# A change to a kernel

A Trainium2 kernel in raw Bass. Each change is traced through the code before it is run; then its result is given, and at the end why.

## The inputs

The reference program's inputs, by name, type and shape:

~~~text
L0_attn_x: float32 [1, 2048, 128]
L0_attn_W_disp: float32 [128, 256]
L0_attn_W_val: float32 [128, 128]
L0_attn_rel_pos_emb: float32 [64, 16]
L0_attn_W_strain: float32 [16, 16]
L0_attn_W_pos: float32 [16, 16]
L0_attn_W_bond: float32 [16, 1]
L0_attn_W_dmg: float32 [16, 16]
L0_attn_b_dmg: float32 [16]
L0_attn_W_dmg_out: float32 [16, 1]
L0_attn_b_dmg_out: float32 [1]
L0_attn_W_cproj: float32 [128, 128]
L0_ffn_m1: float32 [128, 64]
L0_ffn_m2: float32 [64, 8, 64]
L0_ffn_mb: float32 [8, 64]
L0_ffn_w1: float32 [128, 8, 64]
L0_ffn_w2: float32 [64, 8, 128]
L0_ffn_b2: float32 [128]
L1_attn_in_proj_w: float32 [512, 128]
L1_attn_out_proj_w: float32 [128, 256]
L1_attn_conv_w_f: float32 [256, 4]
L1_attn_conv_b_f: float32 [256]
L1_attn_x_proj_w_f: float32 [40, 256]
L1_attn_dt_proj_w_f: float32 [256, 8]
L1_attn_dt_proj_b_f: float32 [256]
L1_attn_A_log_f: float32 [256, 16]
L1_attn_D_f: float32 [256]
L1_attn_conv_w_r: float32 [256, 4]
L1_attn_conv_b_r: float32 [256]
L1_attn_x_proj_w_r: float32 [40, 256]
L1_attn_dt_proj_w_r: float32 [256, 8]
L1_attn_dt_proj_b_r: float32 [256]
L1_attn_A_log_r: float32 [256, 16]
L1_attn_D_r: float32 [256]
L1_ffn_Wg: float32 [128, 128]
L1_ffn_bg: float32 [128]
L1_ffn_We: float32 [8, 128, 128]
L1_ffn_be: float32 [8, 128]
L2_attn_in_proj_w: float32 [384, 128]
L2_attn_in_proj_b: float32 [384]
L2_attn_out_proj_w: float32 [128, 128]
L2_attn_out_proj_b: float32 [128]
L2_attn_Qp_w: float32 [64, 128]
L2_attn_Qp_b: float32 [64]
L2_attn_Kp_w: float32 [64, 128]
L2_attn_Kp_b: float32 [64]
L2_attn_Vp_w: float32 [128, 128]
L2_attn_Vp_b: float32 [128]
L2_attn_lam: float32 []
L2_attn_ff1_w: float32 [512, 128]
L2_attn_ff1_b: float32 [512]
L2_attn_ff2_w: float32 [128, 512]
L2_attn_ff2_b: float32 [128]
L2_attn_ln1_g: float32 [128]
L2_attn_ln1_b: float32 [128]
L2_attn_ln2_g: float32 [128]
L2_attn_ln2_b: float32 [128]
L2_ffn_w1_w: float32 [512, 128]
L2_ffn_w1_s: float32 [512]
L2_ffn_w2_w: float32 [512, 128]
L2_ffn_w2_s: float32 [512]
L2_ffn_h1_w: float32 [512, 512]
L2_ffn_h1_s: float32 [512]
L2_ffn_h2_w: float32 [512, 512]
L2_ffn_h2_s: float32 [512]
L2_ffn_w3_w: float32 [128, 512]
L2_ffn_w3_s: float32 [128]
L3_attn_w_qkv: float32 [384, 128]
L3_attn_w_o: float32 [128, 128]
L3_ffn_w_gate: int32 [384, 128]
L3_ffn_w_up: int32 [384, 128]
L3_ffn_w_down: int32 [128, 384]
~~~

## The kernel

This version passes the check below. Parts that the changes do not touch are left out, as marked.

~~~python
from contextlib import ExitStack
import concourse.bass as bass
from concourse import mybir
P = 128
T = 2048
TB = T // P
C = 128
CH = 512
NCH = T // CH
F32 = mybir.dt.float32
BF16 = mybir.dt.bfloat16
I32 = mybir.dt.int32
# ... lines 13 to 16 left out
class Steps:
    def __init__(self, eng, sem):
        self.eng, self.sem, self.n, self.base = eng, sem, 0, 0
    def __call__(self, ins):
        self.n += 1
        ins.then_inc(self.sem, 1)
# ... lines 23 to 32 left out
    def sb(self, name, shape, dt=F32):
        return self.ctx.enter_context(self.nc.sbuf_tensor(f"{self.tag}_{name}", shape, dt))
    def sem(self, name):
        return self.ctx.enter_context(self.nc.semaphore(f"{self.tag}_{name}"))
# ... lines 37 to 62 left out
def layernorm_transpose(nc, g, tag, load=None, src=None, affine=None, natural=None, transposed=True):
    src = g.X if src is None else src
    with ExitStack() as ctx:
# ... lines 66 to 78 left out
        with nc.Block() as block:
# ... lines 80 to 85 left out
            def _(dve):
                step = Steps(dve, steps)
                for b in range(TB):
                    last = dve.bn_stats(st[:, b, :], src[:, b, :])
# ... lines 90 to 103 left out
                for b in range(0, TB, 2):
                    ins = dve.tensor_scalar(xn[:, b, :], src[:, b, :], mv[:, b, 0:1], rs[:, b:b + 1], ALU.subtract, ALU.mult)
                    if plain:
                        ins.then_inc(norm_ready, 1)
                if not plain:
                    step(ins)
                    dve.wait_ge(norm_act, TB // 2)
                    step(dve.tensor_tensor(xn[:, :, :], xn[:, :, :], affine[0].unsqueeze(1).broadcast_to([P, TB, C]), ALU.mult))
                    dve.tensor_tensor(xn[:, :, :], xn[:, :, :], affine[1].unsqueeze(1).broadcast_to([P, TB, C]), ALU.add).then_inc(norm_ready, TB // 2)
                for q in range(1, NCH if transposed else 1, 2):
                    dve.wait_ge(tr_ready, q + 1)
                    dve.tensor_copy(g.hT[:, q * CH:(q + 1) * CH], g.ps[:, q * CH:(q + 1) * CH]).then_inc(ht_ready, 1)
            @block.scalar
            def _(act):
                act.wait_ge(var_ready, 1)
                act.activation(sd[:, :], ve[:, :], ACT.Sqrt).then_inc(std_ready, 1)
                act.wait_ge(scale_ready, 1)
                for b in range(1, TB, 2):
                    act.activation(xn[:, b, :], src[:, b, :], ACT.Identity, bias=nm[:, b:b + 1], scale=rs[:, b:b + 1]).then_inc(norm_act, 1)
                for q in range(0, NCH if transposed else 0, 2):
                    act.wait_ge(tr_ready, q + 1)
                    act.copy(g.hT[:, q * CH:(q + 1) * CH], g.ps[:, q * CH:(q + 1) * CH]).then_inc(ht_ready, 1)
            @block.tensor
            def _(pe):
                for b in range(TB if transposed else 0):
                    pe.wait_ge(norm_ready if b % 2 == 0 or affine is not None else norm_act, b // 2 + 1 if affine is None else TB // 2)
                    last = pe.transpose(g.ps[:, b * P:(b + 1) * P], xn[:, b, :], g.ident[:, :])
                    if b % 4 == 3:
                        last.then_inc(tr_ready, 1)
def bond_attention(nc, g, I):
    NH, HS, BD, W = 16, 8, 16, 64
    HH = P // BD
    PAD = W
    UB = 2 * W
    NPH = 2 * NCH
    GPP = W // 16
    TPG = 8
# ... lines 141 to 153 stand in the diff
        wc = r.sb("wc", [C, C])
        pos = r.sb("pos", [P, W])
        bd = r.sb("bd", [P, 1])
        hb = r.sb("half_bdo", [P, 1])
        V = r.sb("val", [P, TB, NH, HS + 1])
        VS = r.sb("val_shifted", [P, TB, NH, HS + 1])
        zero = r.sb("zero", [P, HH * UB])
        band = nc.dram_tensor("l0a_band", [2, 4, P, UB * HH], F32, kind="Internal").ap()
        band_zeroed = r.sem("band_zeroed")
        with ExitStack() as ctx2:
            r2 = Room(nc, ctx2, "l0w")
            wd = r2.sb("wd", [C, 2 * P])
            wdT = r2.sb("wdT", [P, 2, C])
            wrep = r2.sb("wrep", [P, 2, BD])
            wblk = r2.sb("wblk", [P, 2, P])
            wpos = r2.sb("wpos", [BD, BD])
            wposr = r2.sb("wposr", [BD, HH, BD])
            relT = r2.sb("relT", [BD, W])
            wo = r2.sb("wo", [P, 2])
            bm = r2.sb("bm", [P, HH])
            bdo = r2.sb("bdo", [P, 1])
            def load(sp, s):
                n = 0
                def ld(dst, src):
                    nonlocal n
                    n += 1
                    sp.dma_start(dst, src, allow_slow_non_contiguous=True).then_inc(s, 16)
                ld(wd[:, :], I["L0_attn_W_disp"])
                ld(wv[:, :], I["L0_attn_W_val"])
                ld(wc[:, :], I["L0_attn_W_cproj"])
                ld(wpos[:, :], I["L0_attn_W_pos"])
                ld(relT[:, :], I["L0_attn_rel_pos_embT"])
                def each_head(dst, src):
                    ld(dst, src.unsqueeze(0).broadcast_to([HH, *src.shape]))
# ... lines 188 to 191 left out
                each_head(bd[:, :], I["L0_attn_b_dmg"].rearrange("(a b) -> a b", b=1))
                ld(bdo[:, :], I["L0_attn_b_dmg_out"].rearrange("(a b) -> a b", b=1).broadcast_to([P, 1]))
                return n
            sel, zr = r2.sem("mask_steps"), r2.sem("zeroed")
            with nc.Block() as block:
                @block.vector
                def _(dve):
                    dve.memset(zero[:, :], 0.0).then_inc(zr, 1)
                    dve.memset(wbs[:, :, :, :], 0.0)
                    dve.memset(A[:, :, :, 0:PAD], 0.0)
# ... lines 202 to 222 left out
            with nc.Block() as block:
                @block.tensor
                def _(pe):
                    for hf in range(2):
                        mm = pe.transpose(g.ps[:, hf * P:(hf + 1) * P], wd[:, hf * P:(hf + 1) * P], g.ident[:, :])
# ... lines 228 to 232 left out
                    for hf in range(2):
                        for k in range(2):
                            n = 2 * hf + k
                            mm = pe.matmul(g.ps[:, CH + n * P:CH + (n + 1) * P], wdT[:, hf, :], wblk[:, k, :], start=True, stop=True)
                    mm.then_inc(comb, 1)
                @block.vector
                def _(dve):
                    for k in range(2):
                        dve.tensor_tensor(wblk[:, k, :].rearrange("p (h c) -> p h c", c=BD),
                                          wrep[:, k, :].unsqueeze(1).broadcast_to([P, HH, BD]),
                                          bm[:, :].unsqueeze(2).broadcast_to([P, HH, BD]), ALU.mult)
                    dve.tensor_copy(wposr[:, :, :], wpos[:, :].unsqueeze(1).broadcast_to([BD, HH, BD])).then_inc(built, 1)
                    dve.wait_ge(tr_ps, 1)
                    dve.tensor_copy(wdT[:, :, :].rearrange("p h c -> p (h c)"), g.ps[:, 0:2 * P]).then_inc(tr_sb, 1)
                    for k in range(2):
                        for n in range(4):
                            dve.tensor_scalar(wbs[:, k, n, 8 * n:8 * n + 8], bm[:, :], wo[:, k:k + 1], None, ALU.mult)
                    dve.tensor_scalar(hb[:, :], bdo[:, :], 0.5, None, ALU.mult)
                    dve.wait_ge(pos_ps, 1)
                    dve.tensor_copy(pos[:, :], g.ps[:, 2 * CH:2 * CH + W])
                    dve.wait_ge(comb, 1)
                    dve.tensor_copy(wc4[:, :, :, :].rearrange("c a b m -> c (a b m)"), g.ps[:, CH:2 * CH])
        dd = r.sb("diff_dve", [P, ND, 4, CH])
        dp = r.sb("diff_pool", [P, NP_, 4, CH])
        th = r.sb("tanh", [P, 2, CH])
        L = r.sb("logits", [P, 2 * GPP, CH])
        E = r.sb("exps", [P, 4, W, HH])
        mx = r.sb("maxima", [P, 4, HH])
        bn = r.sb("band_rows", [P, 4, UB, HH])
        bt = r.sb("band_transposed", [P, NBT, 4, P])
        O = r.sb("o", [P, 4, C])
        OT = r.sb("oT", [C, CH])
        rs = r.sb("inverse_sums", [P, 4, HH])
# ... lines 266 to 272 stand in the diff
        written, loaded = r.sem("band_written"), [r.sem("band_loaded%d" % b) for b in range(4)]
        v_ps, inv, o_done = r.sem("values_in_psum"), r.sem("sums_inverted"), r.sem("o_done")
        ot_ps, ot_sb, y_ps, x_done = r.sem("oT_in_psum"), r.sem("oT_copied"), r.sem("y_in_psum"), r.sem("x_added")
        AQ, LB, BU = 4, 4, 8
        uses = {}
        def use(*key):
            return uses.setdefault(key, len(uses))
# ... lines 280 to 286 stand in the diff
            dg, rest = divmod(rest, TPG)
            k, n = divmod(rest, 4)
            return p, p // 2, p % 2, dg, k, n
        def window(s):
            p, q, hf, dg, k, n = place(s)
            first = A[:, hf, k, q * CH + 16 * dg + n + 1:q * CH + 16 * dg + n + 2]
            return bass.AP(first.tensor, first.offset, [list(first.ap[0]), [4, 4], [1, CH]])
        with nc.Block() as block:
            @block.tensor
            def _(pe):
                def claim(*key):
                    u = use(*key)
                    if u >= len(RING):
                        pe.wait_ge(emptied, u - len(RING) + 1)
                    return bank(RING[u % len(RING)])
                def a_rows(q, hf, k):
                    out = claim("a", q, hf, k)
                    pe.matmul(out, wc4[:, hf, k, :], g.hT[:, q * CH:(q + 1) * CH], start=True, stop=True).then_inc(filled, 1)
                def values_rows(q, shifted):
                    out = claim("v", q, shifted)
                    for b in range(4):
                        t0 = (4 * q + b) * P - (W if shifted else 0)
                        o = out[:, b * P:(b + 1) * P]
                        if t0 < 0:
                            mm = pe.matmul(o[W:P, :], g.hT[:, 0:W], wv[:, :], start=True, stop=True)
                        else:
                            mm = pe.matmul(o, g.hT[:, t0:t0 + P], wv[:, :], start=True, stop=True)
                    mm.then_inc(filled, 1)
                def logits_transpose(p, b):
                    out = claim("l", p, b)
                    pe.wait_ge(logit_done, GPP * (p + 1))
                    for dg in range(GPP):
                        mm = pe.transpose(out[:, dg * P:(dg + 1) * P], L[:, p % 2 * GPP + dg, b * P:(b + 1) * P], g.ident[:, :])
                    mm.then_inc(filled, 1)
                def band_transpose(p, i):
                    b, hq = divmod(i, 2)
# ... lines 323 to 327 left out
                def values(p, i):
                    q, hf = divmod(p, 2)
                    b, hq = divmod(i, 2)
                    pe.wait_ge(emptied, use("b", p, i) + 1)
                    if i == 0 and p > 0:
                        pe.wait_ge(o_done, p)
                        if hf == 0:
                            pe.wait_ge(x_done, q)
                    for h in range(4):
                        col = (b * HH + 4 * hq + h) * (HS + 1)
                        for s in range(2):
                            v = VS if s == 0 else V
                            mm = pe.matmul(g.ps[s * W:(s + 1) * W, VB * CH + col:VB * CH + col + HS + 1],
                                           bt[:, i % NBT, h, s * W:(s + 1) * W], v[:, 4 * q + b, hf * HH + 4 * hq + h, :],
# ... lines 342 to 354 left out
                def tail(w, off):
                    q, hf = divmod(w, 2)
                    if w >= 2 and off < 4:
                        band_transpose(w - 2, 4 + off)
                    if w >= 2 and 1 <= off <= 8:
                        values(w - 2, off - 1)
                    if 1 <= w <= NPH and 5 <= off <= 8:
                        logits_transpose(w - 1, off - 5)
                    if w >= 2 and off == 14 and hf == 1:
                        o_transpose(q - 1)
                    if w < NPH and off == 15 and hf == 1 and q + 1 < NCH:
                        for n in range(AQ):
                            a_rows(q + 1, n // 2, n % 2)
                    if w < NPH and off == 17 and hf == 0:
                        values_rows(q, 0)
                        values_rows(q, 1)
                    if w >= 2 and off == 20 and hf == 1:
                        project(q - 1)
                    if 1 <= w <= NPH and off >= 28:
                        band_transpose(w - 1, off - 28)
                for n in range(AQ):
                    a_rows(0, n // 2, n % 2)
                for s in range(NT):
                    p, q, hf, dg, k, n = place(s)
                    ge, _, _ = slot(s)
                    pe.wait_ge(gelu_done, s + 1)
                    if n == 0 and s >= TPG:
                        pe.wait_ge(tanh_done if k == 0 else logit_done, s // TPG)
                    for c in range(4):
                        mm = pe.matmul(g.ps[32 * c:32 * c + 32, (2 + k) * CH:(3 + k) * CH], wbs[:, k, n, :], ge[:, c, :],
                                       start=(n == 0), stop=(n == 3))
                    mm.then_inc(reduced, 1)
                    tail(p, s % TPP)
                for w in range(NPH, NPH + 2):
                    for off in range(TPP):
                        tail(w, off)
            @block.vector
            def _(dve):
                def a_copy(q, hf, k):
                    u = use("a", q, hf, k)
                    dve.wait_ge(filled, u + 1)
                    dve.tensor_copy(A[:, hf, k, PAD + q * CH:PAD + (q + 1) * CH], bank(RING[u % len(RING)])).then_inc(emptied, 1)
                def values_copy(q, shifted):
                    u = use("v", q, shifted)
                    dve.wait_ge(filled, u + 1)
                    src = bank(RING[u % len(RING)]).rearrange("p (b h e) -> p b h e", b=4, e=HS)
                    if shifted and q == 0:
                        dve.tensor_copy(VS[:, 1:4, :, 0:HS], src[:, 1:4, :, :])
                        dve.tensor_copy(VS[W:P, 0, :, 0:HS], src[W:P, 0, :, :]).then_inc(emptied, 1)
                    else:
                        dve.tensor_copy((VS if shifted else V)[:, 4 * q:4 * q + 4, :, 0:HS], src).then_inc(emptied, 1)
# ... lines 406 to 422 stand in the diff
                        dve.wait_ge(filled, use("l", p - 2, LB - 1) + 1)
                    dve.wait_ge(tanh_done, gi + 1)
                    dve.wait_ge(reduced, TPG * (gi + 1))
                    dve.scalar_tensor_tensor(L[:, gi % (2 * GPP), :], th[:, gi % 2, :], -5.0, bank(3), ALU.mult,
                                             ALU.add).then_inc(logit_done, 1)
                def subtract_max(p, b):
                    u = use("l", p, b)
                    dve.wait_ge(filled, u + 1)
                    if b == 0 and p >= 1:
                        dve.wait_ge(written, 32 * p)
                    raw_l = bank(RING[u % len(RING)]).rearrange("p (d h) -> p d h", h=HH)
                    if p // 2 == 0 and b == 0:
                        dve.tensor_copy(E[:, 0, :, :], raw_l).then_inc(raw, 1)
                        dve.wait_ge(masked, p + 1)
                        raw_l = E[:, 0, :, :]
                    dve.tensor_reduce(mx[:, b, :], raw_l.rearrange("p d h -> p h d"), AX, ALU.max).then_inc(maxd, 1)
                    dve.wait_ge(maxd, LB * p + b + 1)
                    dve.tensor_tensor(E[:, b, :, :], raw_l, mx[:, b, :].unsqueeze(1).broadcast_to([P, W, HH]),
                                      ALU.subtract).then_inc(emptied, 1)
                def band_copy(p, i):
                    u = use("b", p, i)
                    dve.wait_ge(filled, u + 1)
                    if BU * p + i >= NBT:
                        dve.wait_ge(v_ps, BU * p + i - NBT + 1)
                    dve.tensor_copy(bt[:, i % NBT, :, :].rearrange("p h t -> p (h t)"), bank(RING[u % len(RING)])).then_inc(emptied, 1)
                def normalise(p):
                    q, hf = divmod(p, 2)
                    dve.wait_ge(v_ps, BU * (p + 1))
                    if hf == 0 and q:
                        dve.wait_ge(ot_ps, q)
                    vp = g.ps[:, VB * CH:VB * CH + 4 * HH * (HS + 1)].rearrange("p (b h e) -> p b h e", b=4, e=HS + 1)
                    dve.reciprocal(rs[:, :, :], vp[:, :, :, HS:HS + 1].rearrange("p b h e -> p b (h e)")).then_inc(inv, 1)
                    dve.wait_ge(inv, p + 1)
                    dve.tensor_tensor(O[:, :, hf * W:(hf + 1) * W].rearrange("p b (h e) -> p b h e", e=HS), vp[:, :, :, 0:HS],
                                      rs[:, :, :].unsqueeze(3).broadcast_to([P, 4, HH, HS]), ALU.mult).then_inc(o_done, 1)
                def o_copy(q):
                    dve.wait_ge(ot_ps, q + 1)
                    if q:
                        dve.wait_ge(y_ps, q)
                    dve.tensor_copy(OT[:, :], bank(VB)).then_inc(ot_sb, 1)
                def add(q):
                    dve.wait_ge(y_ps, q + 1)
                    x = g.X[:, 4 * q:4 * q + 4, :].rearrange("p b c -> p (b c)")
                    dve.tensor_tensor(x, x, bank(VB), ALU.add).then_inc(x_done, 1)
                def tail(w, off):
                    q, hf = divmod(w, 2)
                    if off % TPG == 5 and 0 < w * GPP + off // TPG <= NT // TPG:
                        logits(w * GPP + off // TPG - 1)
                    if w >= 2 and 4 <= off < 12:
                        band_copy(w - 2, off - 4)
                    if 1 <= w <= NPH and 13 <= off <= 16:
                        subtract_max(w - 1, off - 13)
                    if w >= 2 and off == 16:
                        normalise(w - 2)
                    if w >= 2 and off == 22 and hf == 1:
                        o_copy(q - 1)
# ... lines 479 to 486 stand in the diff
                    if w >= 2 and off == 28 and hf == 1:
# ... lines 488 to 494 stand in the diff
                        a_of_t(p)
                    tail(p, s % TPP)
                    if s % TPG not in D_AT:
                        continue
                    out, _, i = slot(s)
                    if s % TPP == D_AT[0]:
                        dve.wait_ge(at_ready, p + 1)
                    if i >= ND:
                        dve.wait_ge(reduced, (i - ND) // ND * TPG + D_AT[i % ND] + 1)
                    src = window(s)
                    if k == 0:
                        dve.tensor_tensor(out, src, bank(0).unsqueeze(1).broadcast_to([P, 4, CH]), ALU.subtract).then_inc(diff_dve, 1)
                    else:
                        for c in range(4):
                            d = 16 * dg + 4 * c + n
                            ins = dve.scalar_tensor_tensor(out[:, c, :], src[:, c, :], pos[:, d:d + 1], bank(1), ALU.add, ALU.subtract)
                        ins.then_inc(diff_dve, 1)
                for w in range(NPH, NPH + 2):
                    for off in range(TPP):
                        tail(w, off)
            @block.gpsimd
            def _(pool):
                for s in range(NT):
                    p, q, hf, dg, k, n = place(s)
                    if s % TPP == 5 and 1 <= p <= 2:
                        pool.wait_ge(raw, p)
                        pool.affine_select(out=E[:, 0, :, :], in_=E[:, 0, :, :], compare_op=ALU.is_ge, fill=NEG,
                                           base=1 - W, pattern=[[1, W], [0, HH]], channel_multiplier=1).then_inc(masked, 1)
# ... lines 523 to 534 stand in the diff
                    act.wait_ge(emptied, use("l", p, LB - 1) + 1)
                    act.activation(E[:, :, :, :], E[:, :, :, :], ACT.Exp).then_inc(expd, 1)
                for s in range(NT):
                    p, q, hf, dg, k, n = place(s)
                    if s % TPP == 18 and p >= 1:
                        exps(p - 1)
                    if s % TPG == 6:
                        gi = s // TPG
                        act.wait_ge(reduced, TPG * gi + 4)
                        if gi >= 2:
                            act.wait_ge(logit_done, gi - 1)
                        act.activation(th[:, gi % 2, :], bank(2), ACT.Tanh, bias=hb[:, :], scale=0.5).then_inc(tanh_done, 1)
                    ge, sem, i = slot(s)
                    act.wait_ge(sem, i + 1)
                    act.activation(ge, ge, ACT.Gelu).then_inc(gelu_done, 1)
                exps(NPH - 1)
            @block.sync
            def _(sp):
                sp.wait_ge(band_zeroed, 16 * 8)
                for p in range(NPH):
                    sp.wait_ge(expd, p + 1)
                    if p >= 2:
                        for b in range(4):
                            sp.wait_ge(loaded[b], 16 * (p - 1))
                    for s in range(2):
                        dst = bass.AP(band.tensor, (p % 2 * 4 * P + s * W) * UB * HH + HH,
                                      [[(UB + 1) * HH, W], [P * UB * HH, 4], [1, W * HH]])
                        sp.dma_start(dst, E[s * W:(s + 1) * W, :, :, :].rearrange("p b d h -> p b (d h)")).then_inc(written, 16)
                    sp.wait_ge(written, 32 * (p + 1))
                    for b in range(4):
                        if p >= 1:
                            sp.wait_ge(filled, use("b", p - 1, 2 * b + 1) + 1)
                        sp.dma_start(bn[:, b, :, :].rearrange("p u h -> p (u h)"), band[p % 2, b]).then_inc(loaded[b], 16)
                for b in range(4):
                    sp.wait_ge(loaded[b], 16 * NPH)
def masked_ffn(nc, g, I):
# ... lines 571 to 573 left out
    with ExitStack() as ctx:
# ... lines 575 to 582 left out
        def load(sp, s):
# ... lines 584 to 588 left out
            sp.dma_start(b2[:, :], I["L0_ffn_b2"].rearrange("(a c) -> a c", a=1).broadcast_to([P, C])).then_inc(s, 16)
# ... lines 590 to 601 left out
        with nc.Block() as block:
            @block.gpsimd
            def _(pool):
                pool.iota(pri[:, :], [[-1, D2]], base=D2, channel_multiplier=0, allow_small_or_imprecise_dtypes=True).then_inc(const, 1)
                pool.tensor_tensor(g.X[:, :, :], g.X[:, :, :], b2[:, :].unsqueeze(1).broadcast_to([P, TB, C]), ALU.add).then_inc(xb, 1)
                pool.wait_ge(const, 2)
                for b in range(TB):
# ... lines 609 to 611 left out
                    pool.tensor_tensor(pr[:, b % 2, :].rearrange("p (x y) -> p x y", x=D1), eq[:, b % 2, :].rearrange("p (x y) -> p x y", x=D1),
                                       pri[:, :].unsqueeze(1).broadcast_to([P, D1, D2]), ALU.mult).then_inc(tied, 1)
# ... lines 614 to 664 left out
            def _(dve):
# ... lines 666 to 668 left out
                def mask(b):
# ... lines 670 to 674 left out
                    ins = dve.tensor_tensor(grp(eq[:, b % 2, :]), lg, mx[:, b % 2, :].unsqueeze(2).broadcast_to([P, D1, D2]), ALU.is_equal)
                    step(ins)
                    dve.nop().then_inc(hot, 1)
                    dve.nop().then_inc(eqd, 1)
                def pick(b):
# ... lines 680 to 682 left out
                    step(dve.tensor_tensor(grp(eq[:, b % 2, :]), p3, px[:, b % 2, :].unsqueeze(2).broadcast_to([P, D1, D2]), ALU.is_equal))
# ... lines 684 to 700 left out
def mamba(nc, g, I):
    DI, NS, KW, R = 256, 16, 4, 8
    HV = DI // P
    DIRS = ("f", "r")
    PADT = KW - 1
    NB = 2 * NS
    with ExitStack() as ctx:
# ... lines 708 to 715 left out
        Al = r.sb("A", [P, 2, HV, NS])
# ... lines 717 to 722 left out
        def load(sp, s):
            n = 0
            def ld(dst, src):
                nonlocal n
                n += 1
                sp.dma_start(dst, src, allow_slow_non_contiguous=True).then_inc(s, 16)
# ... lines 729 to 740 left out
        with ExitStack() as ctx1:
# ... lines 742 to 754 left out
            with nc.Block() as block:
# ... lines 756 to 826 left out
                def _(dve):
# ... lines 828 to 835 left out
                    for n in range(2 * HV):
                        i, h = divmod(n, HV)
                        dve.wait_ge(xcp, h + 1)
                        at = [(k if i == 0 else 2 * PADT - k) for k in range(KW)]
                        step(dve.tensor_scalar(xc[:, i, h, :], xi[:, h, at[0]:at[0] + T], cw[:, i, h, 0:1], cb[:, i, h:h + 1], ALU.mult, ALU.add))
                        for k in range(1, KW):
                            ins = dve.scalar_tensor_tensor(xc[:, i, h, :], xi[:, h, at[k]:at[k] + T], cw[:, i, h, k:k + 1], xc[:, i, h, :],
                                                           ALU.mult, ALU.add)
                            if k < KW - 1:
                                step(ins)
                        ins.then_inc(convd, 1)
                    for i in range(2):
# ... lines 848 to 850 left out
                        step(dve.tensor_tensor(bcr, bcr, hi[:, :], ALU.subtract))
# ... lines 852 to 854 left out
                        step(dve.tensor_tensor(bcr, bcr, mid[:, :], ALU.subtract))
# ... lines 856 to 860 left out
                        for h in range(HV):
# ... lines 862 to 864 left out
                            step(dve.scalar_tensor_tensor(u[:, h, :], u[:, h, :], 1.0, e[:, h, :], ALU.subtract, ALU.subtract))
                            step(dve.tensor_tensor(dt[:, i, h, :], dt[:, i, h, :], u[:, h, :], ALU.subtract))
# ... lines 867 to 871 left out
        with ExitStack() as ctx2:
# ... lines 873 to 880 left out
            with nc.Block() as block:
                @block.tensor
                def _(pe):
                    def spread(bank, sem, row, i, q):
                        pe.matmul(g.ps[:, bank * CH:(bank + 1) * CH], sel[:, row:row + 1].broadcast_to([3 * NB, P]),
# ... lines 886 to 978 left out
        with ExitStack() as ctx3:
# ... lines 980 to 982 left out
            with nc.Block() as block:
# ... lines 984 to 999 left out
                def _(act):
                    for n in range(HV * NCH):
                        act.wait_ge(zps, n + 1)
                        h, q = divmod(n, NCH)
                        act.activation(sz[:, h, q * CH:(q + 1) * CH], g.ps[:, n * CH:(n + 1) * CH], ACT.Silu).then_inc(szd, 1)
                @block.vector
                def _(dve):
                    for n in range(HV * NCH):
                        h, q = divmod(n, NCH)
# ... lines 1009 to 1014 left out
def gated_experts(nc, g, I):
    E = 8
    with ExitStack() as ctx:
# ... lines 1018 to 1021 left out
        be = r.sb("be", [E, C])
        pri = r.sb("pri", [P, C])
        def load(sp, s):
            sp.dma_start(wg[:, :], I["L1_ffn_Wg"]).then_inc(s, 16)
            sp.dma_start(bg[:, :], I["L1_ffn_bg"].rearrange("(a c) -> a c", a=1).broadcast_to([P, C])).then_inc(s, 16)
# ... lines 1027 to 1044 left out
        with nc.Block() as block:
# ... lines 1046 to 1089 left out
            def _(dve):
                step = Steps(dve, steps)
                for q in range(NCH):
                    dve.wait_ge(lps, q + 1)
                    last = dve.tensor_tensor(lg[:, 4 * q:4 * q + 4, :], g.ps[:, q * CH:(q + 1) * CH].rearrange("p (b c) -> p b c", c=C),
                                             bg[:, :].unsqueeze(1).broadcast_to([P, 4, C]), ALU.add)
                step(last)
                bc = lambda v: v.unsqueeze(2).broadcast_to([P, TB, C])
                step(dve.tensor_reduce(mx[:, :], lg[:, :, :], AX, ALU.max))
                step(dve.tensor_tensor(eq[:, :, :], lg[:, :, :], bc(mx[:, :]), ALU.is_equal))
                dve.tensor_tensor(lg[:, :, :], lg[:, :, :], bc(mx[:, :]), ALU.subtract).then_inc(sub, 1)
                dve.wait_ge(const, 1)
                step(dve.tensor_tensor(eq[:, :, :], eq[:, :, :], pri[:, :].unsqueeze(1).broadcast_to([P, TB, C]), ALU.mult))
# ... lines 1103 to 1109 left out
                for b in range(TB):
                    o = (b % 2) * 2 * CH
                    dve.wait_ge(zps, b + 1)
                    dve.tensor_tensor(z[:, b % 2, :, :], g.ps[:, o:o + 2 * CH].rearrange("p (e f) -> p e f", e=E),
                                      oh[:, b, :].unsqueeze(2).broadcast_to([P, E, C]), ALU.mult).then_inc(zrd, 1)
# ... lines 1115 to 1118 left out
def head_attention(nc, g, tag, wqkv, bias, q_scale, k_scale, out_scale, O):
    BOUND = 40.0
    NH, HS = 16, 8
# ... lines 1122 to 1125 left out
    with ExitStack() as ctx:
# ... lines 1127 to 1137 left out
        def split_guard(dve, step, split):
            for p_ in range(3):
                step(dve.tensor_copy(mp[:, p_, :], mT[:, :]))
                if p_ < 2:
                    step(dve.tensor_tensor(mT[:, :], mT[:, :], mp[:, p_, :], ALU.subtract))
# ... lines 1143 to 1150 left out
        with ExitStack() as ctx1:
# ... lines 1152 to 1163 left out
            with nc.Block() as block:
# ... lines 1165 to 1220 left out
                def _(dve):
# ... lines 1222 to 1224 left out
                    for i in range(2):
                        dve.wait_ge(qcp, i + 1)
                        for q in range(NCH):
# ... lines 1228 to 1231 left out
                            for p_ in range(3):
                                step(dve.tensor_copy(pt[:, m % 2, p_, :], f32[:, i, cols]))
                                if p_ < 2:
                                    step(dve.tensor_tensor(f32[:, i, cols], f32[:, i, cols], pt[:, m % 2, p_, :], ALU.subtract))
# ... lines 1236 to 1252 left out
                    else:
                        for b in range(TB):
                            ins = dve.tensor_tensor(Va[:, b, :, 0:HS], g.ps[:, b * P:(b + 1) * P].rearrange("p (h e) -> p h e", e=HS),
                                                    bias[2].rearrange("p (h e) -> p h e", e=HS), ALU.add)
                        ins.then_inc(vcp, 1)
                @block.sync
                def _(sp):
                    sp.wait_ge(onesd, 1)
                    sp.dma_start(Ks[PR:KR, :, :], onesb[:, :].unsqueeze(1).broadcast_to([3, NH * NCH, CH])).then_inc(stacked, 16)
                    for m in range(2 * NCH):
                        i, q = divmod(m, NCH)
# ... lines 1264 to 1310 left out
        with ExitStack() as ctx3:
# ... lines 1312 to 1329 left out
            with nc.Block() as block:
                @block.tensor
                def _(pe):
                    def slot_free(seg, turn):
                        before = seg * TURNS + turn - NST
                        s_, t_ = divmod(before, TURNS)
                        if before < 0 or (t_ in XTURN and s_ == 0):
                            return
                        if t_ in XTURN:
                            pe.wait_ge(xrd, 2 * (s_ - 1) + XTURN.index(t_) + 1)
                        else:
                            pe.wait_ge(expd, s_ * SEG + t_ - sum(t_ > x for x in XTURN) + 1)
                    def scores(n, j):
                        seg, kt = divmod(n, TB)
                        hg, qc = divmod(seg, NQ)
# ... lines 1345 to 1352 left out
                    def values(n, c):
                        seg, kt = divmod(n, TB)
# ... lines 1355 to 1373 left out
                    for n in range(NSEG * TB):
                        seg, kt = divmod(n + 1, TB)
                        more = n + 1 < NSEG * TB
                        if more and seg and kt in XKT:
                            i = XKT.index(kt)
# ... lines 1379 to 1389 left out
                def _(act):
                    with act.Fori(0, NSEG // 2) as pair:
                        for u in range(2 * TB):
                            odd, kt = divmod(u, TB)
# ... lines 1394 to 1400 left out
                def _(dve):
# ... lines 1402 to 1404 left out
                    def finish(seg, i, slot):
                        hg, qc = divmod(seg, NQ)
# ... lines 1407 to 1410 left out
                        for j in range(4):
                            h = hg * 4 + j
                            ins = dve.scalar_tensor_tensor(O[:, b0:b0 + 4, h * HS:(h + 1) * HS], o[:, :, j, 0:HS], out_scale,
                                                           rc[:, :, j].unsqueeze(2).broadcast_to([P, 4, HS]), ALU.mult, ALU.mult)
                        step(ins)
# ... lines 1416 to 1425 left out
def transpose_blocks(pe, g, src, first, sem):
    for b in range(TB):
        mm = pe.transpose(g.ps[:, first + b * P:first + (b + 1) * P], src[:, b, :], g.ident[:, :])
    mm.then_inc(sem, 1)
def find_cut(nc, g, E, kk, Z, var, cut, need, general):
    ITERS, A = 6, TB // 2
    AIM = kk - 4.4
    SPREAD = 90.0
    with ExitStack() as ctx:
        r = Room(nc, ctx, "cut")
        at = r.sb("at", [P, 2, TB])
# ... lines 1437 to 1449 left out
        with nc.Block() as block:
            @block.scalar
            def _(act):
                act.activation(sd[:, :], var, ACT.Sqrt).then_inc(sdr, 1)
                with act.Fori(0, ITERS) as i:
                    for b in range(A, TB):
                        if b == A:
                            act.wait_ge(probe, i + 1)
                        if b >= A + 2:
                            act.wait_ge(counted, i * A + (b - A - 1))
                        act.activation(junka[:, b % 2, :], E[:, b, :], ACT.Sign, bias=nt[:, b:b + 1], accum_out=at[:, 1, b:b + 1]).then_inc(counted, 1)
                    act.wait_ge(counted, i * A + A)
            @block.vector
            def _(dve):
                step = Steps(dve, steps)
                dve.wait_ge(sdr, 1)
                step(dve.tensor_scalar(at[:, 0, :], Z[:, :], 1.0 / T, None, ALU.mult))
                step(dve.scalar_tensor_tensor(at[:, 0, :], sd[:, :], 0.8416, at[:, 0, :], ALU.mult, ALU.add))
                delta = SPREAD / (T * 0.28)
                dve.scalar_tensor_tensor(lo[:, 0, :], sd[:, :], -delta, at[:, 0, :], ALU.mult, ALU.add)
                dve.scalar_tensor_tensor(hi[:, 0, :], sd[:, :], delta, at[:, 0, :], ALU.mult, ALU.add)
# ... lines 1471 to 1474 left out
                PER = 7 + A + 1 + 7 + 1 + 3 + 1 + 3
                with dve.Fori(0, ITERS) as i:
                    step.enter(i, PER)
                    step(dve.tensor_tensor(w[:, :, :], hi[:, :, :], lo[:, :, :], ALU.subtract))
                    step(dve.reciprocal(w[:, 1, :], w[:, 1, :]))
                    step(dve.scalar_tensor_tensor(w[:, 1, :], lo[:, 1, :], AIM, w[:, 1, :], ALU.subtract, ALU.mult))
                    step(dve.tensor_scalar(w[:, 1, :], w[:, 1, :], -0.2, -0.8, ALU.min, ALU.max))
                    step(dve.tensor_tensor(w[:, 0, :], w[:, 0, :], w[:, 1, :], ALU.mult))
                    step(dve.tensor_tensor(at[:, 0, :], lo[:, 0, :], w[:, 0, :], ALU.subtract))
                    step(dve.tensor_scalar(nt[:, :], at[:, 0, :], -1.0, None, ALU.mult))
                    dve.sem_inc(probe, 1)
                    for b in range(A):
                        step(dve.tensor_scalar(junk[:, b % 2, :], E[:, b, :], at[:, 0, b:b + 1], 0.0, ALU.is_ge, ALU.add, accum_out=at[:, 1, b:b + 1]))
                    dve.wait_ge(counted, i * A + A)
                    step(dve.tensor_scalar(at[:, 1, A:TB], at[:, 1, A:TB], 0.5, T * 0.5, ALU.mult, ALU.add))
                    step(dve.tensor_scalar(ok[:, :], at[:, 1, :], kk - 8.5, None, ALU.is_ge))
                    step(dve.scalar_tensor_tensor(ok[:, :], at[:, 1, :], kk - 0.5, ok[:, :], ALU.is_le, ALU.mult))
                    step(dve.tensor_scalar(v[:, :], at[:, 1, :], -1.0, float(kk), ALU.mult, ALU.add))
                    step(dve.tensor_tensor(v[:, :], v[:, :], ok[:, :], ALU.mult))
                    step(dve.tensor_tensor(need[:, :], need[:, :], v[:, :], ALU.max))
                    step(dve.tensor_tensor(ok[:, :], ok[:, :], at[:, 0, :], ALU.mult))
                    step(dve.tensor_tensor(cut[:, :], cut[:, :], ok[:, :], ALU.max))
                    step(dve.tensor_scalar(u[:, :], at[:, 1, :], AIM, None, ALU.is_ge))
                    for end, sign in ((lo, 1.0), (hi, -1.0)):
                        if sign < 0:
                            step(dve.tensor_scalar(u[:, :], u[:, :], -1.0, 1.0, ALU.mult, ALU.add))
                        step(dve.tensor_tensor(d[:, :, :], at[:, :, :], end[:, :, :], ALU.subtract))
                        step(dve.tensor_tensor(d[:, :, :], d[:, :, :], u[:, :].unsqueeze(1).broadcast_to([P, 2, TB]), ALU.mult))
                        step(dve.tensor_tensor(end[:, :, :], end[:, :, :], d[:, :, :], ALU.add))
                step.leave(ITERS)
                for b in range(A, TB):
                    step(dve.tensor_scalar(junk[:, b % 2, :], E[:, b, :], cut[:, b:b + 1], 0.0, ALU.is_ge, ALU.add, accum_out=at[:, 1, b:b + 1]))
                step(dve.tensor_scalar(need[:, A:TB], at[:, 1, A:TB], -1.0, float(kk), ALU.mult, ALU.add))
# ... lines 1508 to 1532 left out
def keep_by_bisection(dve, steps, E, kk, room, kept):
    ITERS = 31
# ... lines 1535 to 1537 left out
    def count(at):
        for b in range(TB):
            step(dve.tensor_scalar(junk[:, :], E[:, b, :], at[:, b:b + 1], 0.0, ALU.is_ge, ALU.add, accum_out=cnt[:, b:b + 1]))
# ... lines 1541 to 1556 left out
    for b in range(TB):
        e = E[:, b, :]
        step(dve.tensor_scalar(rank[:, :], e, hi[:, b:b + 1], None, ALU.is_ge))
        step(dve.scalar_tensor_tensor(tie[:, :], e, lo[:, b:b + 1], rank[:, :], ALU.is_ge, ALU.subtract))
# ... lines 1561 to 1565 left out
def dual_attention(nc, g, I):
# ... lines 1567 to 1569 left out
    with ExitStack() as ctx:
# ... lines 1571 to 1575 left out
        with ExitStack() as ctx0:
# ... lines 1577 to 1580 left out
            def load(sp, s):
                sp.dma_start(w[:, :, :].rearrange("c i o -> c (i o)"), I["L2_attn_in_proj_wT"]).then_inc(s, 16)
                sp.dma_start(bqk[:, :], I["L2_attn_in_proj_b"][0:2 * C].rearrange("(i p) -> p i", p=P), allow_slow_non_contiguous=True).then_inc(s, 16)
                sp.dma_start(bv[:, :], I["L2_attn_in_proj_b"][2 * C:3 * C].rearrange("(a c) -> a c", a=1).broadcast_to([P, C])).then_inc(s, 16)
                sp.dma_start(bp[:, 0:1], I["L2_attn_Qp_b"].rearrange("(p a) -> p a", a=1), allow_slow_non_contiguous=True).then_inc(s, 16)
                sp.dma_start(bp[:, 1:2], I["L2_attn_Kp_b"].rearrange("(p a) -> p a", a=1), allow_slow_non_contiguous=True).then_inc(s, 16)
                sp.dma_start(lam[:, 0:1], I["L2_attn_lam"].rearrange("(p a) -> p a", a=1).broadcast_to([P, 1]), allow_slow_non_contiguous=True).then_inc(s, 16)
# ... lines 1588 to 1609 left out
        with ExitStack() as ctx0:
# ... lines 1611 to 1614 left out
            with nc.Block() as block:
                @block.sync
                def _(sp):
                    rest_loads = 0
                    def ld(dst, src, slow=False):
                        nonlocal rest_loads
                        rest_loads += 1
                        sp.dma_start(dst, src, allow_slow_non_contiguous=slow).then_inc(rest, 16)
                    sp.dma_start(wo[:, :], I["L2_attn_out_proj_wT"]).then_inc(first, 16)
                    for i, nm in enumerate(("out_proj_b", "Vp_b", "ff2_b", "ln1_g", "ln1_b", "ln2_g", "ln2_b")):
                        v = I["L2_attn_" + nm].rearrange("(a c) -> a c", a=1).broadcast_to([P, C])
# ... lines 1626 to 1644 left out
                def _(dve):
# ... lines 1646 to 1648 left out
                    for q in range(NCH):
                        dve.wait_ge(yps, 4 * q + 4)
                        dve.tensor_tensor(dense[:, 4 * q:4 * q + 4, :], g.ps[:, T + q * CH:T + (q + 1) * CH].rearrange("p (b c) -> p b c", c=C),
                                          rows[:, 0, :].unsqueeze(1).broadcast_to([P, 4, C]), ALU.add).then_inc(dd, 1)
        with ExitStack() as ctx1:
            r1 = Room(nc, ctx1, "l2s")
            E = r1.sb("E", [P, TB, T])
# ... lines 1656 to 1664 left out
            with ExitStack() as ctx2:
# ... lines 1666 to 1670 left out
                with nc.Block() as block:
# ... lines 1672 to 1708 left out
                    def _(dve):
                        dve.wait_ge(vps, 1)
                        dve.tensor_tensor(V[:, :, :], g.ps[:, 0:T].rearrange("p (b c) -> p b c", c=C),
                                          rows[:, 1, :].unsqueeze(1).broadcast_to([P, TB, C]), ALU.add).then_inc(vcp, 1)
                        def sample(b):
                            dve.wait_ge(exd, b + 1)
                            for k in range(2):
                                ins = dve.bn_stats(st[:, b, k, :], E[:, b, k * (T // 2):(k + 1) * (T // 2):2])
                            ins.then_inc(smp, 1)
# ... lines 1718 to 1728 left out
            with ExitStack() as ctx3:
# ... lines 1730 to 1739 left out
                with nc.Block() as block:
                    @block.tensor
                    def _(pe):
# ... lines 1743 to 1750 left out
                        def turn(n):
                            q, kt = divmod(n, TB)
# ... lines 1753 to 1760 left out
                        def weigh(n):
                            q, kt = divmod(n, TB)
# ... lines 1763 to 1776 left out
                    def _(pool):
                        flag = pool.value_load(general[0:1, 0:1], min_val=0, max_val=1)
                        with pool.If(flag < 1):
                            for b in range(TB):
                                pool.wait_ge(found, b + 1)
                                pool.tensor_tensor(E[:, b, :], E[:, b, :], rest[:, b % 2, :], ALU.subtract).then_inc(kept, 1)
# ... lines 1783 to 1804 left out
                    def _(dve):
# ... lines 1806 to 1816 left out
                        for q in range(NCH):
                            dve.wait_ge(otr, q + 1)
                            for j in range(4):
                                b = 4 * q + j
                                ins = dve.scalar_tensor_tensor(dense[:, b, :], g.ps[:, (6 + q % 2) * CH + j * P:(6 + q % 2) * CH + (j + 1) * P],
                                                               ssum[:, b:b + 1], dense[:, b, :], ALU.mult, ALU.add)
                            ins.then_inc(fin, 1)
        with ExitStack() as ctx4:
# ... lines 1825 to 1839 left out
            with nc.Block() as block:
# ... lines 1841 to 1863 left out
                def _(pool):
                    pool.tensor_tensor(x1[:, :, :], x1[:, :, :], rows[:, 2, :].unsqueeze(1).broadcast_to([P, TB, C]), ALU.add).then_inc(add, 1)
# ... lines 1866 to 1876 left out
def ternary_ffn(nc, g, I):
    H = 512
    K = H // P
    with ExitStack() as ctx:
# ... lines 1881 to 1888 left out
        def load(sp, s):
# ... lines 1890 to 1897 left out
            sp.dma_start(s3[:, :], I["L2_ffn_w3_s"].rearrange("(a c) -> a c", a=1).broadcast_to([P, C])).then_inc(s, 16)
# ... lines 1899 to 1906 left out
        with nc.Block() as block:
            @block.tensor
            def _(pe):
# ... lines 1910 to 1919 left out
                for layer in range(2):
                    src = a if layer == 0 else b_
                    for n in range(N1):
# ... lines 1923 to 1930 left out
                        for k in range(K):
                            mm = pe.matmul(g.ps[:, (4 + i % 4) * CH:(5 + i % 4) * CH], h12[:, layer, k, m * P:(m + 1) * P],
                                           src[:, k, q * CH:(q + 1) * CH], start=(k == 0), stop=(k == K - 1))
# ... lines 1934 to 1943 left out
            def _(act):
# ... lines 1945 to 1949 left out
                for i in range(2 * N1):
                    layer, n = divmod(i, N1)
# ... lines 1952 to 2037 left out
def plain_attention(nc, g, I):
    S = T
    with ExitStack() as ctx:
# ... lines 2041 to 2048 left out
        O = r.sb("O", [P, TB, C])
# ... lines 2050 to 2084 left out
def build_program(nc, I, out, layers=LAYERS):
# ... lines 2086 to 2117 left out
    I = {k[3:]: nc.dram_tensor(k, a.shape, mybir.dt.from_np(a.dtype), kind="ExternalInput").ap() for k, a in arrays.items()}
# ... lines 2119 to 2122 left out
~~~

## The check

Each version is built for the chip and then run in the instruction-level simulator with its race detector on. The run must end, and the outputs must be finite and agree with the reference within bounds. A version can fail by a data race, a semaphore race, a deadlock, NaN or inf, wrong values, a read of memory that it has not written, or a refusal by the build. The simulator fills memory that was never written with NaN and refuses most reads of bytes that still belong to an earlier tile.

## Change 1, to the kernel above

~~~diff
--- before.py
+++ after.py
@@ -141,13 +141,13 @@
     TPP = GPP * TPG
     NT = NPH * TPP
     ND, NP_, NBT = 5, 3, 4
-    D_AT = (3, 4, 5, 6, 7)
+    D_AT = (0, 1, 2, 3, 7)
+    P_AT = (4, 5, 6)
     RING = (4, 5, 6)
     VB = 7
     with ExitStack() as ctx:
         r = Room(nc, ctx, "l0a")
         A = r.sb("A", [P, 2, 2, PAD + T])
-        atb = r.sb("a_of_t", [P, 2, CH])
         wbs = r.sb("reducers", [P, 2, 4, 32])
         wc4 = r.sb("wcomb", [C, 2, 2, P])
         wv = r.sb("wv", [C, C])
@@ -266,7 +266,7 @@
         diff_dve, diff_pool = r.sem("diff_dve"), r.sem("diff_pool")
         gelu_done, reduced = r.sem("gelu_done"), r.sem("reduced")
         tanh_done, logit_done = r.sem("tanh_done"), r.sem("logit_done")
-        at_ready, atb_ready = r.sem("a_of_t_in_psum"), r.sem("a_of_t_in_sbuf")
+        at_ready = r.sem("a_of_t_in_psum")
         filled, emptied = r.sem("ring_filled"), r.sem("ring_emptied")
         maxd, expd = r.sem("max_done"), r.sem("exp_done")
         raw, masked = r.sem("first_block_copied"), r.sem("first_block_masked")
@@ -280,7 +280,7 @@
         def bank(n):
             return g.ps[:, n * CH:(n + 1) * CH]
         def slot(s):
-            i = s // TPG * len(D_AT) + D_AT.index(s % TPG) if s % TPG in D_AT else s // TPG * NP_ + s % TPG
+            i = s // TPG * len(D_AT) + D_AT.index(s % TPG) if s % TPG in D_AT else s // TPG * NP_ + P_AT.index(s % TPG)
             return (dd[:, i % ND, :, :], diff_dve, i) if s % TPG in D_AT else (dp[:, i % NP_, :, :], diff_pool, i)
         def place(s):
             p, rest = divmod(s, TPP)
@@ -406,17 +406,11 @@
                 def a_of_t(p):
                     q, hf = divmod(p, 2)
                     at = slice(PAD + q * CH, PAD + (q + 1) * CH)
+                    dve.wait_ge(emptied, use("a", q, 1, 1) + 1)
                     if p:
                         dve.wait_ge(diff_dve, len(D_AT) * GPP * p)
                     dve.tensor_scalar(bank(0), A[:, hf, 0, at], bd[:, :], None, ALU.subtract)
                     dve.tensor_copy(bank(1), A[:, hf, 1, at]).then_inc(at_ready, 1)
-                def a_of_t_sbuf(p):
-                    q, hf = divmod(p, 2)
-                    dve.wait_ge(emptied, use("a", q, 1, 1) + 1)
-                    if p >= 2:
-                        dve.wait_ge(diff_pool, (p - 1) * GPP * NP_)
-                    dve.tensor_scalar(atb[:, p % 2, :], A[:, hf, 0, PAD + q * CH:PAD + (q + 1) * CH], bd[:, :], None,
-                                      ALU.subtract).then_inc(atb_ready, 1)
                 def logits(gi):
                     p = gi // GPP
                     if p >= 2 and gi % GPP == 0:
@@ -479,8 +473,6 @@
                     if w < NPH and off == 23 and hf == 1 and q + 1 < NCH:
                         for n in range(AQ):
                             a_copy(q + 1, n // 2, n % 2)
-                    if w + 1 < NPH and off == 24:
-                        a_of_t_sbuf(w + 1)
                     if w < NPH and off == 25 and hf == 0:
                         values_copy(q, 0)
                         values_copy(q, 1)
@@ -488,7 +480,6 @@
                         add(q - 1)
                 for n in range(AQ):
                     a_copy(0, n // 2, n % 2)
-                a_of_t_sbuf(0)
                 for s in range(NT):
                     p, q, hf, dg, k, n = place(s)
                     if s % TPP == 0:
@@ -523,12 +514,16 @@
                     if s % TPG in D_AT:
                         continue
                     out, _, i = slot(s)
-                    if s % TPP == 0:
-                        pool.wait_ge(atb_ready, p + 1)
+                    if s % TPP == P_AT[0]:
+                        pool.wait_ge(emptied, use("a", q, 1, 1) + 1)
                     if i >= NP_:
-                        pool.wait_ge(reduced, (i - NP_) // NP_ * TPG + i % NP_ + 1)
-                    pool.tensor_tensor(out, window(s), atb[:, p % 2, :].unsqueeze(1).broadcast_to([P, 4, CH]),
-                                       ALU.subtract).then_inc(diff_pool, 1)
+                        pool.wait_ge(reduced, (i - NP_) // NP_ * TPG + P_AT[i % NP_] + 1)
+                    src = window(s)
+                    for c in range(4):
+                        d = 16 * dg + 4 * c + n
+                        ins = pool.scalar_tensor_tensor(out[:, c, :], src[:, c, :], pos[:, d:d + 1],
+                                                        A[:, hf, 1, PAD + q * CH:PAD + (q + 1) * CH], ALU.add, ALU.subtract)
+                    ins.then_inc(diff_pool, 1)
             @block.scalar
             def _(act):
                 def exps(p):
~~~

### Trace

1. Hunks in the diff's order.
- Constants: `D_AT` (3,4,5,6,7) → (0,1,2,3,7); new `P_AT = (4, 5, 6)`. `ND`, `NP_`, `NBT` stay 5, 3, 4. The SBUF tensor `atb` goes.
- Semaphore `atb_ready` goes.
- `slot`: the pool index is now `P_AT.index(s % TPG)`.
- `a_of_t` gains a wait on `emptied`; `a_of_t_sbuf` and its two calls go.
- Pool: a wait on `emptied` at `s % TPP == P_AT[0]`, a `reduced` wait through `P_AT`, and four `scalar_tensor_tensor` per tile that read `A`, `pos` and the window, and write `dp`.

2. Sizes. W = 64, so GPP = 4; TPG = 8, TPP = 32, NPH = 8, NT = 256. In each group of eight, tiles 0..3 have k=0, n=0..3 and tiles 4..7 have k=1, n=0..3. Vector makes 0,1,2,3,7; pool makes 4,5,6, so pool tiles are all k=1.

3. Arithmetic of the pool tiles. On Vector, k=1 is `src + pos[d] - bank(1)`, where bank(1) is a copy of `A[:, hf, 1, at]`. Pool computes the same with `A` read directly, d = 16*dg + 4*c + n, at most 48+12+2 = 62 of 64 columns. Vector's k=0 tiles subtract bank(0) = A − bd, which is what `atb` held. The values agree. No pool operand lies in PSUM, which GpSimd cannot reach.

4. Are `pos` and `A` written before pool reads them? `pos` is copied by Vector in an earlier `nc.Block`, as is `wc4`, which PE reads in this one without another semaphore. `A` for chunk q comes from `a_copy`; the pool wait `use("a", q, 1, 1) + 1` at local tile 4 covers all four copies of q, since they are the ring uses up to that one. The window's last column is q*512 + 48 + 3 + 1 + 12 + 511 = q*512 + 575, equal to PAD + q*512 + 511, so it stays within chunk q. `a_copy(q + 1)` writes above it.

5. Slot reuse. Pool tile i reuses the slot of i−3, the same position one group earlier. For s=12: i=3, wait `reduced >= 0*8 + P_AT[0] + 1 = 5`, which is tile 4. For s=14: i=5, wait 7, tile 6. Vector at s=8: i=5, wait 0*8 + D_AT[0] + 1 = 1, tile 0; at s=15: i=9, wait 8, tile 7. For the last pool tile s=254: i=95, wait 92//3*8 + 6 + 1 = 247, tile 246. All name the right tile.

6. Vector's at-tile. At local 0, `a_of_t(p)` waits on `emptied` for chunk q's copies. For p=2 these were issued at w=1, off 23, earlier on the same queue. `diff_dve >= 20*p` equals the 5*4 tiles of each past phase, and `at_ready >= p+1` follows directly because `D_AT[0]` is 0. No block there, and banks 0 and 1 keep Vector as sole user.

7. The waits of pool that were not edited. The diff leaves this in the pool loop, before the `continue`:
`if s % TPP == 5 and 1 <= p <= 2: pool.wait_ge(raw, p)`.
Before the change, pool tiles were locals 0,1,2, so at local 5 it had already produced everything group 0 of the phase needs from it. Now locals 4,5,6 are its tiles. At s=37 (p=1, local 5) pool has issued tile 36 only, and waits for `raw >= 1` before tiles 37 and 38. Does anything that leads to `raw` need tile 37?

8. Who increments `raw`. Only `subtract_max(p, 0)` with p//2 == 0, by `dve.tensor_copy(E[:, 0, :, :], raw_l).then_inc(raw, 1)`. The first is `subtract_max(0, 0)`, called from `tail(1, 13)`, at s = 32+13 = 45 of Vector's loop.

9. What precedes it in `tail(1, 13)`. The first statement is `if off % TPG == 5 and 0 < w * GPP + off // TPG <= NT // TPG`. With off=13, 13 % 8 = 5 and 1*4 + 1 = 5, so `logits(4)` is issued before `subtract_max(0, 0)`. It waits `tanh_done >= 5` and `reduced >= TPG * 5 = 40`.

10. Can `reduced` reach 40 while pool is stopped? PE increments `reduced` once per tile in order, and tile s waits for `gelu_done >= s + 1`. Tile 37 needs `gelu_done >= 38`. ACT at s=37 does `act.wait_ge(sem, i + 1)` with sem = `diff_pool` and i = 4*3 + 1 = 13, so it needs `diff_pool >= 14`. Pool increments that for its fourteenth tile, tile 37, which lies behind the `raw` wait. `reduced` therefore stops at 37 at most. `tanh_done >= 5` fails too: ACT issues that tanh at s=38.

11. Can Vector reach `subtract_max(0, 0)` another way? Its queue is in order and the Block function issues `logits(4)` first; the only calls of `subtract_max` are in `tail`. The earlier Vector tiles do not change this: locals 8..11 wait for tiles 32..35, all Vector-made. At w=1, off 5, `logits(3)` needs `reduced >= 32`, which phase 0 gives with no `raw` wait. So Vector arrives at s=45 and stops at `logits(4)`.

12. The cycle closes: pool (s=37) waits for Vector's `raw`; Vector (s=45) waits for `reduced` 40 or `tanh_done` 5; PE and ACT wait for pool's tile 37. No timing opens it. In the old order, tiles 32..34 came before the wait and 35..39 were Vector's, so 40 was reachable.

13. Remaining doubt: `pool.scalar_tensor_tensor` with a [P,1] scalar is new on this engine. The Trainium skill's GPSIMD page names `tensor_tensor`, `iota`, `memset` and `tensor_copy` there, but does not say whether this form is accepted or refused. A refusal by the build would come earlier than the hang, but no printed line establishes one.

14. Weighing. Values, slot reuse, ranges and new waits hold. The unmoved `raw` wait at local 5 now sits in front of pool tiles that the producer of `raw` needs, certain on every schedule. The forecast is a deadlock in phase 1, with a build refusal of the pool instruction as the lesser possibility.

Verdict before the run: it deadlocks (chance of passing: 2 in 100).

### Result

The version was refused by the build.

~~~text
ValueError: I-3912: Engine Pool is invalid for TensorScalarPtr instruction. Must be DVE. A scalar_tensor_tensor runs only on the Vector engine (DVE), and the compiler refuses the program. Use nc.vector.scalar_tensor_tensor
  line 2115, in kernel: build_program(nc, I, out)
  line 2087, in build_program: layer(nc, g, I)
  line 506, in bond_attention: @block.gpsimd
  line 524, in _: ins = pool.scalar_tensor_tensor(out[:, c, :], src[:, c, :], pos[:, d:d + 1],
~~~

## Trying a fix

The message I-3912 says that the Pool engine cannot run the TensorScalarPtr instruction and that a `scalar_tensor_tensor` runs only on the Vector engine. Its line 524 is `ins = pool.scalar_tensor_tensor(...)`, which change 1 put in place of one `pool.tensor_tensor`. A repair that keeps these tiles on Pool must form `src + pos[d] - A` there with accepted instructions: for instance, one `tensor_tensor` adds the four `pos` columns, spaced by 4 and broadcast over CH, and a second subtracts `A`. The second reads what the first wrote, so it needs a wait or an explicit drain between them; here it gets a wait on a semaphore of its own. The `raw` wait at local 5 must move too, since steps 7 to 12 show it closing a cycle. After local 6, tiles 36 to 38 are issued and `reduced` can reach 40. No other printed Pool code has the refused form.

~~~diff
--- before.py
+++ after.py
@@ -267,5 +267,5 @@
         gelu_done, reduced = r.sem("gelu_done"), r.sem("reduced")
         tanh_done, logit_done = r.sem("tanh_done"), r.sem("logit_done")
-        at_ready = r.sem("a_of_t_in_psum")
+        at_ready, pos_added = r.sem("a_of_t_in_psum"), r.sem("pos_added")
         filled, emptied = r.sem("ring_filled"), r.sem("ring_emptied")
         maxd, expd = r.sem("max_done"), r.sem("exp_done")
@@ -508,5 +508,5 @@
                 for s in range(NT):
                     p, q, hf, dg, k, n = place(s)
-                    if s % TPP == 5 and 1 <= p <= 2:
+                    if s % TPP == 7 and 1 <= p <= 2:
                         pool.wait_ge(raw, p)
                         pool.affine_select(out=E[:, 0, :, :], in_=E[:, 0, :, :], compare_op=ALU.is_ge, fill=NEG,
@@ -519,10 +519,10 @@
                     if i >= NP_:
                         pool.wait_ge(reduced, (i - NP_) // NP_ * TPG + P_AT[i % NP_] + 1)
-                    src = window(s)
-                    for c in range(4):
-                        d = 16 * dg + 4 * c + n
-                        ins = pool.scalar_tensor_tensor(out[:, c, :], src[:, c, :], pos[:, d:d + 1],
-                                                        A[:, hf, 1, PAD + q * CH:PAD + (q + 1) * CH], ALU.add, ALU.subtract)
-                    ins.then_inc(diff_pool, 1)
+                    d = 16 * dg + n
+                    pool.tensor_tensor(out, window(s), pos[:, d:d + 13:4].unsqueeze(2).broadcast_to([P, 4, CH]),
+                                       ALU.add).then_inc(pos_added, 1)
+                    pool.wait_ge(pos_added, i + 1)
+                    pool.tensor_tensor(out, out, A[:, hf, 1, PAD + q * CH:PAD + (q + 1) * CH].unsqueeze(1).broadcast_to([P, 4, CH]),
+                                       ALU.subtract).then_inc(diff_pool, 1)
             @block.scalar
             def _(act):
~~~

Pool now issues only `tensor_tensor`, a form it already ran here, and keeps the order add, then subtract. `pos_added` rises once per Pool tile, so `i + 1` is exact, and it takes the place of the removed `atb_ready`. At local 7 Pool has issued all that `logits(4)` and `logits(8)` need before `raw`. The largest slice end is 48 + 2 + 13 = 63, within 64. A remaining risk is a wait in left-out code; a pass is likely. Chance of passing: 88 in 100.

The patched version passed the check.

The pass confirms that the two `tensor_tensor` build and that the version runs to its end; it was not run on a chip. The patch cures the fault for the check. It replaces the four fused instructions of each Pool tile with two `tensor_tensor` and a wait between them. Moving the `raw` wait to local 7 was not tested alone. "Pool now issues only `tensor_tensor`" is false: `affine_select` stays.

## Why change 1 failed

The rule that decides is an engine rule of the build, and it comes from the message: the fused scalar-and-tensor form belongs to Vector alone. Shapes, values and waits play no part in it. Before the change Pool held tiles with k=0, which need one plain subtraction; every tile that also adds a `pos` column was made by `dve`, where the fused form is legal.

On a chip. The build refuses this version, so no program exists and nothing reaches a chip.

The trace in hindsight. Step 13 found the right line, "`pool.scalar_tensor_tensor` with a [P,1] scalar is new on this engine", then set it behind the hang because "no printed line establishes one". Legality was thus left open, although a refusal precedes any run. The printed code gave a hint: every other printed `scalar_tensor_tensor` is issued by `dve`, while the Pool compute printed before the change is `iota`, `tensor_tensor` and `affine_select`. That is a hint only; the rule itself is the checker's.

Steps 7 to 12 recount correctly, but no run showed their cycle: the build stopped the first version, and the patched version has the wait after local 6. The forecast's error was the ranking of the two faults.

To carry over. When a change moves work from Vector to Pool, settle for each instruction whether Pool accepts that operation before tracing semaphores; `scalar_tensor_tensor` is refused there. A build refusal ranks ahead of any hang, however certain the hang.
